# A change to a kernel

A Trainium2 kernel in raw Bass. Each change is traced through the code before it is run; then its result is given, and at the end why.

## The inputs

From the reference program:

~~~python
kernel_name = 'mk_xattn_ffn_d4_seqx_r4_07dc72'
~~~

The reference program's inputs, by name, type and shape:

~~~text
x: float32 [8, 256, 256]
ctx_1024: float32 [8, 256, 256]
itok_SxS2_0_2016: int32 [256, 256]
L0_xattn_igate_w: float32 [8, 768]
L0_xattn_igate_b: float32 [8]
L0_xattn_fgate_w: float32 [8, 768]
L0_xattn_fgate_b: float32 [8]
L0_xattn_rpe: float32 [2017, 256]
L0_xattn_ln_w: float32 [256]
L0_xattn_ln_b: float32 [256]
L0_ffn_w_shared_in: float32 [256, 512]
L0_ffn_w_shared_out: float32 [256, 256]
L0_ffn_w1_shared: float32 [256, 512]
L0_ffn_w2: float32 [8, 256, 256]
L0_ffn_w_gate: float32 [256, 8]
L0_ffn_gate_bias: float32 [8]
L1_xattn_Wq: float32 [256, 256]
L1_xattn_Wkv: float32 [32, 256]
L1_xattn_Wc: float32 [256, 256]
L1_ffn_Wr: float32 [8, 256]
L1_ffn_Wqkv: float32 [8, 256, 384]
L1_ffn_Wo: float32 [8, 128, 256]
L2_xattn_Wk: float32 [256, 256]
L2_xattn_bk: float32 [256]
L2_xattn_Wq: float32 [256, 256]
L2_xattn_bq: float32 [256]
L2_xattn_Wc: float32 [256, 256]
L2_xattn_bc: float32 [256]
L2_ffn_w_router: float32 [256, 16]
L2_ffn_w_fc: float32 [16, 256, 128]
L2_ffn_w_gate: float32 [16, 256, 128]
L2_ffn_w_proj: float32 [16, 128, 256]
L3_xattn_w_q: float32 [256, 256]
L3_xattn_b_q: float32 [256]
L3_xattn_w_kv: float32 [256, 512]
L3_xattn_b_kv: float32 [512]
L3_xattn_w_out: float32 [256, 256]
L3_xattn_b_out: float32 [256]
L3_ffn_w_gate: float32 [256, 16]
L3_ffn_w1: float32 [16, 256, 256]
L3_ffn_w2: float32 [16, 256, 256]
L3_ffn_wc: float32 [16, 256, 256]
~~~

## The kernel

This version passes the check below. Parts that the changes do not touch are left out, as marked.

~~~python
from contextlib import ExitStack
import concourse.bass as bass
from concourse import mybir
P = 128
B, S, D = 8, 256, 256
TT = S // P
KD = D // P
F32 = mybir.dt.float32
BF16 = mybir.dt.bfloat16
I32 = mybir.dt.int32
U32 = mybir.dt.uint32
ALU = mybir.AluOpType
# ... lines 13 to 18 left out
        self.eng, self.sem, self.before, self.planned, self.n = eng, sem, before, planned, 0
    def step(self, instruction, apart=None):
        self.n += 1
        instruction.then_inc(self.sem, 1)
        self.eng.wait_ge(self.sem, self.before + self.n)
        if apart is not None:
            self.eng.sem_inc(apart, 1)
# ... lines 26 to 30 left out
def bc(ap, shape):
    return ap.to_broadcast(shape)
# ... lines 33 to 47 left out
    for _ in range(3):
# ... lines 49 to 91 left out
class Space:
# ... lines 93 to 95 left out
    def sb(self, name, shape, dt=F32):
        return self.ctx.enter_context(self.nc.sbuf_tensor(f"{self.tag}_{name}", shape, dt))
    def sem(self, name):
        self.sems.append(self.nc.alloc_semaphore(name=f"{self.tag}_{name}"))
        return self.sems[-1]
# ... lines 101 to 103 left out
def phase_ffn0(nc, io, X, bank, ident, iota, apart):
    E, H = 8, 256
    with ExitStack() as ctx:
        sp = Space(nc, ctx, "f0")
        sb, sem = sp.sb, sp.sem
# ... lines 109 to 142 left out
        def _(pe):
# ... lines 144 to 146 left out
            def turn(b, last):
# ... lines 148 to 153 left out
                for which in range(2):
                    if which == 1:
                        pe.wait_ge(part_used, b * PARTS + 1)
                    for n in range(4):
                        ps = bank[2 + 2 * which + n // 2]
# ... lines 159 to 186 left out
        def _(act):
            with act.Fori(0, B) as b:
                act.wait_ge(xt_turned, b + 1)
                act.activation(xT[:, :, :].rearrange("p k s -> p (k s)"), bank[0][:, :], ACT.Copy).then_inc(xt_ready, 1)
                act.wait_ge(z_ready, b + 1)
                act.activation(ez[:, :, :], lg[:, :, :], ACT.Exp).then_inc(exp_ready, 1)
                for which in range(2):
                    act.wait_ge(up_done, b * 2 + which + 1)
                    act.activation(gate[:, which, :], bank[2 + 2 * which][:, :], ACT.Silu).then_inc(silu_ready, 1)
        @block.vector
        def _(dve):
# ... lines 198 to 226 left out
            dve.sem_inc(part_used, 1)
# ... lines 228 to 233 left out
HEADS, HD = 16, 16
TERMS = 6
ROWS = TERMS * HD
AUG = 3
# ... lines 238 to 243 stand in the diff
SPLIT = 3
def split_rest(eng, st, src, rest, parts, done, apart):
# ... lines 246 to 249 left out
def phase_attention(nc, io, X, C, CT, PS, ident, iota, apart, layer):
    shared_kv = layer == 1
    KH = 1 if shared_kv else HEADS
    PIECES = {1: ["xT", None, "qp", "kvp", "sc", None, "ohT", "mkv"],
              2: ["xT", None, "qp", "kp", None, None, None, None],
# ... lines 255 to 261 stand in the diff
            if has_a:
                out += [("A", i) for i in A_PIECES[g]]
# ... lines 264 to 273 left out
    class Ring:
        def __init__(self, names, fixed, b):
            self.names, self.fixed, self.b = names, fixed, b
        def bank(self, name):
            return 4 + (self.fixed + self.names.index(name)) % 2
        def filled(self, name):
            return self.b * len(FULL) + self.fixed + self.names.index(name) + 1
        def taken(self, name):
            return self.emptied_before(name) + 1
# ... lines 283 to 286 left out
    apart, apart_pool, apart_sync, apart_pe = apart
    with ExitStack() as ctx:
        sp = Space(nc, ctx, f"a{layer}")
        sb, sem = sp.sb, sp.sem
# ... lines 291 to 300 left out
        xT, oT = sb("xT", [P, KD, S]), sb("oT", [P, KD, S])
        cT = sb("cT", [P, KD, S]) if layer != 2 else None
        qT = sb("qT", [P, KD, S])
        kT = sb("kT", [P, KD, S]) if not shared_kv else sb("kT", [HD, 1, S])
        KP = kT.shape[0]
        q_rest, k_rest = sb("q_rest", [P, KD, S]), sb("k_rest", list(kT.shape))
        q_parts = sb("q_parts", [P, 3, KD, S], BF16)
# ... lines 308 to 320 stand in the diff
            oh, ohT = sb("one_hot", [P, TT, S]), sb("one_hotT", [P, TT, S])
            oh_ready = sem("one_hot_ready")
        weights, const_ready = sem("weights"), sem("constants_ready")
        xn_ready, cT_ready = sem("xn_ready"), sem("cT_ready")
        q_split, k_split = sem("q_split"), sem("k_split")
        stacked = [sem(f"stacked{i}") for i in range(BUFS)]
        nm_split, nm_stacked = sem("nm_split"), sem("nm_stacked")
# ... lines 328 to 335 stand in the diff
        n_weights = {1: 3, 2: 6, 3: 8}[layer]
        Q_READS = 3 if not shared_kv else TERMS
        K_WRITES = 16 * 3 * (1 if shared_kv else KD)
        FILL = 16 * (Q_READS + 1)
        q_dram = nc.dram_tensor(f"a{layer}_q_parts_dram", [BUFS, 3, D, S], BF16, kind="Internal").ap()
        k_dram = nc.dram_tensor(f"a{layer}_k_parts_dram", [BUFS, TERMS, KH * HD, S], BF16, kind="Internal").ap()
        def run(turn, prologue, eng):
            prologue()
            with eng.Fori(0, (B - 2) // BUFS) as three:
                for i in range(BUFS):
                    now, a, f = ((BUFS * three + n, n % BUFS, three + n // BUFS + 1) for n in (i, i + 1, i + 2))
# ... lines 347 to 360 left out
        def _(sync):
# ... lines 362 to 387 left out
            def stack(f):
                b, buf, _ = f
                sync.wait_ge(q_split, b + 1)
# ... lines 391 to 393 left out
                for run_ in Q_RUNS:
                    if shared_kv:
                        for part in range(run_):
                            sync.dma_start(Q[buf][at:at + HD, :, :], q_dram[buf, part].rearrange("(h d) l -> d h l", d=HD)).then_inc(stacked[buf], 16)
                            at += HD
                    else:
                        src = q_dram[buf, 0:run_].rearrange("s (d h) l -> (s d) h l", h=HEADS)
                        sync.dma_start(Q[buf][at:at + run_ * HD, :, :], src).then_inc(stacked[buf], 16)
# ... lines 402 to 414 left out
                sync.dma_start(K[buf][0:ROWS, :, :], k_dram[buf].rearrange("c (d h) l -> (c d) h l", h=KH)).then_inc(stacked[buf], 16)
            def stack_max(a):
                b, par, fill = a
                sync.wait_ge(nm_split, b + 1)
                for s in range(AUG):
                    sync.dma_start(Q[par][ROWS + s:ROWS + s + 1, :, :], nm_parts[:, s:s + 1, :]).then_inc(nm_stacked, 16)
# ... lines 421 to 424 left out
            def turn(now, a, f, ring):
# ... lines 426 to 428 left out
                    stack_max(a)
# ... lines 430 to 444 stand in the diff
                split_q(st, r[0], (0, 0, 1))
                split_q(st, r[1], (1, 1, 1))
                st.end()
            def turn(now, a, f, ring):
                if f:
                    st = Steps(pool, own_p, (now[0] + 2) * SPLIT, SPLIT)
# ... lines 451 to 454 left out
        def _(pe):
            def fill(ring, name):
                if not ring.first_on_bank(name):
                    pe.wait_ge(ring_emptied[ring.bank(name) - 4], ring.emptied_before(name))
                return PS[:, ring.bank(name), :]
            def copied(ring, name):
                pe.wait_ge(ring_emptied[ring.bank(name) - 4], ring.taken(name))
# ... lines 462 to 467 left out
            def front(ring, name, f):
# ... lines 469 to 477 left out
                if name == "v":
                    pe.wait_ge(cT_ready, b + 1)
                    ps = fill(ring, name)
# ... lines 481 to 484 left out
                if name == "kvp":
                    pe.wait_ge(cT_ready, b + 1)
                    ps = fill(ring, name)
# ... lines 488 to 491 left out
                if name == "sc":
                    copied(ring, "qp")
                    ps = fill(ring, name)
# ... lines 495 to 501 left out
                if name == "mkv":
                    copied(ring, "kvp")
                    copied(ring, "ohT")
                    ps = fill(ring, name)
# ... lines 506 to 511 left out
                mm.then_inc(ring_filled, 1)
            def piece_a(ring, i, a):
# ... lines 514 to 517 left out
                ps = fill(ring, ("A", i))
# ... lines 519 to 521 left out
                mm.then_inc(ring_filled, 1)
            def turn_max(ring, a):
                for i in (14, 15):
                    copied(ring, ("A", i))
                ps = fill(ring, "nm")
                for t in range(TT):
                    mm = pe.transpose(ps[0:HEADS, t * P:(t + 1) * P], MX[:, t, :], ident[:, :])
                mm.then_inc(ring_filled, 1)
            def logits(now, g):
# ... lines 531 to 536 stand in the diff
                        mm = pe.matmul(PS[:, 2 * (g % 2) + m, j * S:(j + 1) * S],
# ... lines 538 to 559 stand in the diff
                        front(r[i], name, (i, i, 1))
                for i in range(16):
                    piece_a(r[2], i, (0, 0, 1))
                turn_max(r[2], (0, 0, 1))
            def turn(now, a, f, ring):
                b = now[0]
                for g in range(GROUPS):
                    logits(now, g)
# ... lines 568 to 580 stand in the diff
                for name, tiles in PROJ:
                    ps = fill(ring, name)
                    for t in tiles:
                        for k in range(KD):
                            mm = pe.matmul(ps[:, t * D:(t + 1) * D], oT[:, k, t * P:(t + 1) * P], wo[:, k, :],
                                           start=(k == 0), stop=(k == KD - 1))
                    mm.then_inc(ring_filled, 1)
            run(turn, prologue, pe)
        @block.scalar
        def _(act):
            def take(ring, name, dst, high=None, **how):
                act.wait_ge(ring_filled, ring.filled(name))
                if high is not None:
                    act.activation(high, PS[0:dst.shape[0], ring.bank(name), 0:512 if dst.shape[0] == P else S], ACT.Copy, **how)
                act.activation(dst, PS[0:dst.shape[0], ring.bank(name), 0:512 if dst.shape[0] == P else S], ACT.Copy, **how
                               ).then_inc(ring_emptied[ring.bank(name) - 4], 1)
            def flat(tile):
                return tile[:, :, :].rearrange("p k s -> p (k s)")
            def take_biased(ring, name, dst, high, bias, scale):
                act.wait_ge(ring_filled, ring.filled(name))
# ... lines 601 to 603 left out
                i.then_inc(ring_emptied[ring.bank(name) - 4], 1)
            def front(ring, name, f):
                b = f[0]
                later = not isinstance(b, int) or b > 0
                if name == "xT":
                    take(ring, name, flat(xT))
                    if layer != 2:
                        act.activation(cT[:, :, :], CT[:, :, bass.ds(b * S, S)], ACT.Copy).then_inc(cT_ready, 1)
                if name == "qp":
                    if later:
                        act.wait_ge(q_split, b)
# ... lines 615 to 626 left out
            def take_max(ring, a):
                b = a[0]
                if not (isinstance(b, int) and b == 0):
                    act.wait_ge(nm_split, b)
                    act.wait_ge(nm_stacked, 16 * AUG * b)
                take(ring, "nm", nm[:, :], nm_parts[:, 0, :], scale=-1.0)
# ... lines 633 to 643 stand in the diff
                    act.wait_ge(bias_ready, 1)
                r = start_rings()
# ... lines 646 to 649 left out
            def turn(now, a, f, ring):
                for g in range(GROUPS):
                    exp(now, g)
                    if f and PIECES[g]:
# ... lines 654 to 660 stand in the diff
        def _(dve):
            def emptied(ring, name):
                return ring_emptied[ring.bank(name) - 4]
            def front(st, ring, name, f):
                b = f[0]
                ps = PS[:, ring.bank(name), :]
                if name == "kvp":
                    dve.wait_ge(ring_filled, ring.filled(name))
                    dve.tensor_copy(kvp[:, :, :].rearrange("p t n -> p (t n)"), ps[:, 0:TT * 2 * HD]).then_inc(emptied(ring, name), 1)
                if name == "sc":
                    dve.wait_ge(ring_filled, ring.filled(name))
                    dve.sem_inc(apart, 1)
# ... lines 673 to 678 left out
                    i.then_inc(emptied(ring, name), 1)
                    dve.wait_ge(emptied(ring, name), ring.taken(name))
# ... lines 681 to 684 left out
                if name == "mkv":
                    later = not isinstance(b, int) or b > 0
                    dve.wait_ge(ring_filled, ring.filled(name))
                    if later:
                        dve.wait_ge(k_split, b)
# ... lines 690 to 701 stand in the diff
                name = "mkv" if shared_kv else "kp"
                dve.wait_ge(ring_emptied[ring.bank(name) - 4], ring.taken(name))
                split_rest(dve, st, kT[:, :, :], k_rest[:, :, :], lambda s: k_parts[:, s, :, :], k_split, apart)
            def split_max(st, ring):
                dve.wait_ge(ring_emptied[ring.bank("nm") - 4], ring.taken("nm"))
                split_rest(dve, st, nm[:, :], nm_rest[:, :], lambda s: nm_parts[:, s, :], nm_split, apart)
            FRONT_STEPS = SPLIT + {1: 2 + 1 + 1 + 2, 2: 0, 3: 0}[layer]
            def row_max(ring, i):
                t, h = i // GROUPS, 2 * (i % GROUPS)
                name = ("A", i)
                dve.wait_ge(ring_filled, ring.filled(name))
                dve.tensor_reduce(MX[:, t, h:h + 2], PS[:, ring.bank(name), :].rearrange("p (h m) -> p h m", h=2),
                                  AX.X, ALU.max).then_inc(emptied(ring, name), 1)
            START_STEPS = 3 * LN_STEPS + 2 * FRONT_STEPS + SPLIT
            def prologue():
# ... lines 717 to 719 left out
                for i in range(2):
                    if i:
                        dve.wait_ge(ring_filled, r[0].filled("xT"))
# ... lines 723 to 726 left out
                dve.wait_ge(ring_filled, r[1].filled("xT"))
                layer_norm(dve, st, X, 2 * TT, work, xn, xn_ready, apart)
                for i in range(16):
# ... lines 730 to 736 stand in the diff
                if not a:
                    before -= LN_STEPS + FRONT_STEPS
                st = Steps(dve, own_v, before,
                           BACK_STEPS + (LN_STEPS + FRONT_STEPS) * bool(f) + SPLIT * bool(a))
                for g in range(GROUPS):
# ... lines 742 to 746 left out
                    if f and g == (GROUPS - 1 if shared_kv else SPLIT_K_AT):
                        split_k(st, ring)
                    if a and g == NM_AT:
                        split_max(st, ring)
# ... lines 751 to 761 stand in the diff
                for name, tiles in PROJ:
                    dve.wait_ge(ring_filled, ring.filled(name))
                    for t in tiles:
                        i = dve.tensor_tensor(X[:, b * TT + t, :], PS[:, ring.bank(name), t * D:(t + 1) * D],
                                              X[:, b * TT + t, :], ALU.add)
                    i.then_inc(emptied(ring, name), 1)
# ... lines 768 to 771 left out
        for par in range(2):
# ... lines 773 to 775 left out
def phase_ffn2(nc, io, X, PS, ident, iota, apart, later_than, all_ones):
# ... lines 777 to 779 left out
    apart_v, apart_pool, apart_sync, apart_pe = apart
    with ExitStack() as ctx:
        sp = Space(nc, ctx, "f2")
        sb, sem = sp.sb, sp.sem
# ... lines 784 to 967 left out
def phase_ffn1(nc, io, X, PS, ident, iota, apart):
# ... lines 969 to 975 left out
    apart_v, apart_pool, apart_sync, apart_pe = apart
    with ExitStack() as ctx:
        sp = Space(nc, ctx, "f1")
        sb, sem = sp.sb, sp.sem
# ... lines 980 to 989 left out
        count, ones, slotv, sig = sb("count", [E, S]), sb("ones", [E, S]), sb("slot", [E, S]), sb("sigmoid", [E, S])
# ... lines 991 to 999 left out
        pr, prT, avT = sb("probs", [P, 2, P]), sb("probsT", [P, 2, P]), sb("avT", [P, B * CAP])
# ... lines 1001 to 1167 left out
        def _(dve):
# ... lines 1169 to 1201 left out
            for e in range(E):
# ... lines 1203 to 1218 left out
                dve.tensor_tensor(pr[:, :, :], pr[:, :, :], bc(den[:, :, None], [P, 2, P]), ALU.mult).then_inc(s["scaled"], 1)
# ... lines 1220 to 1224 left out
MH, MHD = 8, 32
MK = P // MHD
HOPS = S + P
def phase_hops(nc, io, X, CT, PS, ident, apart, qT, hop):
    RING = 4
    CH = 16
    apart_v, apart_pool, apart_sync, apart_pe = apart
    with ExitStack() as ctx:
        sp = Space(nc, ctx, "h0")
        sb, sem = sp.sb, sp.sem
# ... lines 1235 to 1257 left out
        def _(pool):
# ... lines 1259 to 1261 left out
            def gather(c, half, peeled):
                if not peeled:
                    wait_apart(pool, s["turned"], 4 * c - 4, apart_pool)
                pool.tensor_copy(idx_now[:, half, :], idx[:, bass.ds(c * CH, CH)]).then_inc(s["idx_ready"], 1)
                wait_apart(pool, s["idx_ready"], c + 1, apart_pool)
                for g in range(4):
                    if not peeled:
                        wait_apart(pool, s["turned"], 4 * c + g - RING + 1, apart_pool)
                    for j in range(4):
                        pool.indirect_dma_start(
                            out=rows[:, g, j, :], out_offset=None, in_=io["L0_xattn_rpe"],
                            in_offset=bass.IndirectOffsetOnAxis(ap=idx_now[:, half, 4 * g + j:4 * g + j + 1], axis=0),
# ... lines 1274 to 1276 left out
            with pool.Fori(1, HOPS // (2 * CH)) as i:
                for half in range(2):
# ... lines 1279 to 1287 stand in the diff
                for k in range(KD):
                    if not (isinstance(n[0], int) and n[0] < 2):
# ... lines 1290 to 1293 left out
            def multiply(n, g, half):
# ... lines 1295 to 1304 left out
                mm.then_inc(s["multiplied"], 1)
# ... lines 1306 to 1317 left out
            last = HOPS // CH
# ... lines 1319 to 1329 stand in the diff
                for k in range(KD):
                    for h in range(MK):
                        r = slice(h * MHD, (h + 1) * MHD)
                        src = qT[r, k, :].rearrange("p (b v) -> p v b", b=B)[:, bass.ds(v0, CH), :]
                        i = act.activation(q_bd[r, half, k, :, h, :], src, ACT.Copy)
# ... lines 1335 to 1337 left out
            def chunk(c, v0, T0, half, build_next=True):
                for g in range(4):
                    act.wait_ge(s["turned"], 4 * c + g + 1)
                    if not (isinstance(c, int) and 4 * c + g < 2):
                        act.wait_ge(s["multiplied"], 4 * c + g - 1)
                    act.activation(rowsT[:, g % 2, 1, :], PS[:, 2 * (g % 2) + 1, :], ACT.Copy).then_inc(s["half1_copied"], 1)
# ... lines 1344 to 1356 left out
        @block.vector
# ... lines 1358 to 1364 stand in the diff
                first = isinstance(c, int) and c == 0
                for g in range(4):
                    dve.wait_ge(s["turned"], 4 * c + g + 1)
                    if not (first and g < 2):
                        dve.wait_ge(s["multiplied"], 4 * c + g - 1)
# ... lines 1370 to 1372 left out
            def take(c, g):
                dve.wait_ge(s["multiplied"], 4 * c + g + 1)
# ... lines 1375 to 1388 left out
def mlstm_heads(nc, io, X, C, CT, PS, ident, identb, apart, qT, hop):
    GATES, FROW = 6, 32
    apart_v, apart_pool, apart_sync, apart_pe = apart
    with ExitStack() as ctx:
        sp = Space(nc, ctx, "m0")
        sb, sem = sp.sb, sp.sem
# ... lines 1395 to 1399 left out
        ones = sb("ones", [MH, S])
# ... lines 1401 to 1426 left out
        def _(pool):
# ... lines 1428 to 1443 left out
            def spread(b, k):
                for n in range(MK):
                    r = slice(n * MHD, (n + 1) * MHD)
                    pool.tensor_copy(qm[r, k, n, :], qT[r, k, bass.ds(b * S, S)]).then_inc(s["qm_ready"], 1)
                pool.wait_ge(s["qm_ready"], MK * (KD * b + k + 1))
            def turn(b, par, last):
                for n in range(MH):
                    pool.wait_ge(s["decay_ready"], b * MH + n + 1)
                    pool.sem_inc(apart_pool, 1)
                    pool.wait_ge(s["summed"], b * MH + n + 1)
                    pool.tensor_tensor(Ct[:, n % 2, :], A[:, n % 2, :], Dd[:, n % 2, :], ALU.mult).then_inc(s["multiplied"], 1)
                    if not last and n % MK == MK - 1:
                        pool.wait_ge(s["multiplied"], b * MH + n + 1)
# ... lines 1457 to 1461 left out
        def _(pe):
# ... lines 1463 to 1467 left out
            def turn_rows(b):
                wait_apart(pe, s["rows_ready"], b + 1, apart_pe)
                for t in range(TT):
                    for n, src in enumerate((g, FG)):
                        mm = pe.transpose(PS[:, 5, (2 * t + n) * MH:(2 * t + n + 1) * MH], src[:, t * P:(t + 1) * P], ident[0:MH, 0:MH])
# ... lines 1473 to 1479 stand in the diff
                    pe.matmul(PS[:, 6 + q, n * MHD:(n + 1) * MHD], Ct[:, n % 2, at:at + P], C[:, bass.ds(b * TT + m, 1), n * MHD:(n + 1) * MHD],
                              start=(at != S), stop=(at != P))
                for q, at, m in parts:
                    mm = pe.matmul(PS[:, 6 + q, D + n:D + n + 1], Ct[:, n % 2, at:at + P], one_col[:, :], start=(at != S), stop=(at != P))
                mm.then_inc(s["pv_done"], 1)
# ... lines 1485 to 1514 left out
        def _(act):
            def keys(b, k):
                act.activation(kT[:, k, :], CT[:, k, bass.ds(b * S, S)], ACT.Copy, scale=float(MHD) ** -0.5).then_inc(s["kT_ready"], 1)
# ... lines 1518 to 1522 left out
            def by_token(b, par):
                act.wait_ge(s["by_token_done"], b + 1)
                ps = PS[:, 5, 0:TT * 2 * MH].rearrange("p (t n e) -> p t n e", t=TT, n=2)
                act.activation(tok[par][:, :, 0, :], ps[:, :, 0, :], ACT.Copy)
                act.activation(tok[par][:, :, 1, :], ps[:, :, 1, :], ACT.Exp, scale=-1.0).then_inc(s["by_token_ready"], 1)
            def turn(b, par, last):
# ... lines 1529 to 1535 stand in the diff
                        if n == 1:
# ... lines 1537 to 1548 left out
        def _(dve):
# ... lines 1550 to 1555 left out
            def rows(st, b, par):
                dve.wait_ge(s["ln_ready"], b + 1)
                st.step(dve.scalar_tensor_tensor(z[:, :], z[:, :], 0.0, a[:, :], ALU.min, ALU.subtract))
                st.step(dve.tensor_tensor_scan(F[:, :], ones[:, :], z[:, :], 0.0, ALU.mult, ALU.add))
# ... lines 1560 to 1562 left out
                dve.tensor_tensor(FG[:, :], G[:, :], F[:, :], ALU.add).then_inc(s["rows_ready"], 1)
            def turn(b, par, last):
# ... lines 1565 to 1571 stand in the diff
                            forget_abs(st, b + 1)
                        if n == 3:
                            rows(st, b + 1, 1 - par)
                dve.wait_ge(s["pv_done"], b * MH + MH)
                st.step(dve.tensor_copy(n1[:, :, :], SUM))
                st.step(dve.scalar_tensor_tensor(n1[:, :, :], n1[:, :, :], -1.0, n1[:, :, :], ALU.mult, ALU.max))
                st.step(dve.tensor_tensor(n1[:, :, :], n1[:, :, :], tok[par][:, :, 1, :], ALU.max))
                st.step(dve.tensor_scalar(n1[:, :, :], n1[:, :, :], 1e-6, None, ALU.add))
# ... lines 1580 to 1586 stand in the diff
                st.step(dve.tensor_tensor(sq[:, :, :, :], h[:, :, :, :], h[:, :, :, :], ALU.mult))
                st.step(dve.tensor_reduce(ve[:, :, :], sq[:, :, :, :], AX.X, ALU.add))
                st.step(dve.tensor_scalar(ve[:, :, :], ve[:, :, :], 1.0 / MHD, LN_EPS, ALU.mult, ALU.add))
                rsqrt(st, dve, ve[:, :, :], y[:, :, :], u[:, :, :])
                st.step(dve.tensor_tensor(h[:, :, :, :], h[:, :, :, :], bc(y[:, :, :, None], full), ALU.mult))
                flat = h[:, :, :, :].rearrange("p t h d -> p t (h d)")
                st.step(dve.tensor_tensor(flat, flat, bc(lnw[:, None, :], [P, TT, D]), ALU.mult))
# ... lines 1594 to 1599 stand in the diff
            dve.wait_ge(s["w1"], 1)
            st = Steps(dve, s["own_v"], 0, ROW_STEPS)
# ... lines 1602 to 1606 left out
def phase_ffn3(nc, io, X, PS, ident, iota, apart, later_than, all_ones, slots_zeroed):
# ... lines 1608 to 1611 left out
    apart_v, apart_pool, apart_sync, apart_pe = apart
    slots_in, slots_out = io["slots_in"], io["slots_out"]
    with ExitStack() as ctx:
        sp = Space(nc, ctx, "f3")
        sb, sem = sp.sb, sp.sem
# ... lines 1617 to 1633 left out
        with ExitStack() as early:
# ... lines 1635 to 1648 left out
            ones = sbe("ones", [P, E])
# ... lines 1650 to 1658 left out
            def _(pe):
                def turn_x(b, par):
                    pe.wait_ge(s["xn_ready"], b + 1)
                    turn_tokens(pe, PS[:, 0, :], xn[par], ident).then_inc(s["xT_turned"], 1)
# ... lines 1663 to 1674 left out
                flat = chosen[:, :, :].rearrange("p t e -> p (t e)")
# ... lines 1676 to 1704 left out
            def _(dve):
# ... lines 1706 to 1730 left out
                flat = lambda x: x[:, :, :].rearrange("p e t -> p (e t)")
# ... lines 1732 to 1812 left out
            def step(j, i, quad, head=False, tail=False):
                par = i % 2
                fixed = isinstance(j, int)
                if not (fixed and j >= NT):
                    up(j, par, fixed and j < 2)
                if not (fixed and not 1 <= j < NT + 1):
                    turn_hidden(j - 1, 1 - par, fixed and j - 1 < 2)
                if not (fixed and j + 1 >= NT):
                    ni = i + 1
                    turn_slots(j + 1, 1 - par, (ni // 2) % 2, (16 * (quad + ni // 4 + 1), fixed and j + 1 < 2))
                if not (fixed and j < 2):
                    down(j - 2, par, fixed and j - 2 < 2)
# ... lines 1825 to 1850 left out
            def step(j, i, quad):
                par = i % 2
                fixed = isinstance(j, int)
                if not (fixed and j >= NT):
                    silu(j, par, fixed and j < 2)
                if not (fixed and not 1 <= j < NT + 1):
                    hidden(j - 1, 1 - par, fixed and j - 1 < 2)
                if not (fixed and j < 2):
                    q, pi = (quad, i - 2) if i >= 2 else (quad - 1, i + 2)
                    output(j - 2, par, pi // 2, None if fixed and j - 2 < 4 else 16 * q)
# ... lines 1861 to 1884 left out
            def step(j, par):
                fixed = isinstance(j, int)
                dve.wait_ge(s["silu_ready"], j + 1)
                if not (fixed and j < 2):
                    dve.wait_ge(s["h_turned"], j - 1)
                dve.tensor_tensor(hid[:, par, :], gate[:, par, :], PS[:, par, H:2 * H], ALU.mult).then_inc(s["hidden_ready"], 1)
                if not (fixed and j + 1 >= NT):
                    copy_slots(j + 1, 1 - par, fixed and j + 1 < 2)
# ... lines 1893 to 1909 left out
def build_phases(nc, io, out, phases):
    with ExitStack() as ctx:
        PS = ctx.enter_context(nc.psum_tensor("banks", [P, 8, 512], F32))
        bank = [PS[:, i, :] for i in range(8)]
        sp = Space(nc, ctx, "all")
        X = sp.sb("x", [P, (B + 1) * TT, D])
        C = sp.sb("ctx", [P, B * TT, D])
        CT = sp.sb("ctxT", [P, KD, B * S])
        ident = sp.sb("ident", [P, P])
# ... lines 1919 to 1923 left out
        apart_pool, apart_sync, apart_pe = sp.sem("pool_apart"), sp.sem("sync_apart"), sp.sem("tensor_apart")
# ... lines 1925 to 2021 left out
~~~

## The check

Each version is built for the chip and then run in the instruction-level simulator with its race detector on. The run must end, and the outputs must be finite and agree with the reference within bounds. A version can fail by a data race, a semaphore race, a deadlock, NaN or inf, wrong values, a read of memory that it has not written, or a refusal by the build. The simulator fills memory that was never written with NaN and refuses most reads of bytes that still belong to an earlier tile.

## Change 1, to the kernel above

~~~diff
--- before.py
+++ after.py
@@ -238,6 +238,8 @@
 Q_RUNS = (3, 2, 1)
 K_RUNS = (3, 2, 1)
 BUFS = 3
+VW = 2 * HD
+QUAD = P // VW
 GROUPS = HEADS // 2
 A_FROM = (0, 3, 7, 11, 14, 16, 16, 16, 16)
 NM_AT, SPLIT_K_AT, NORM_AT = 5, 4, 6
@@ -255,7 +257,7 @@
               3: ["xT", None, "qp", "kp", "v", None, None, None]}[layer]
     A_PIECES = [range(A_FROM[g], A_FROM[g + 1]) for g in range(GROUPS)]
     PROJ = [("pr", (0, 1))] if layer == 2 else [("pr0", (0,)), ("pr1", (1,))]
-    TAIL = ["oT"] + [name for name, _ in PROJ]
+    TAIL = ["back0", "back1", "oT"] + [name for name, _ in PROJ]
     def uses(has_a, has_f):
         out = []
         for g in range(GROUPS):
@@ -308,13 +310,14 @@
         k_parts = sb("k_parts", [KP, 3, kT.shape[1], S], BF16)
         Q = [sb(f"q_stack{i}", [ROWS + AUG, HEADS, S], BF16) for i in range(BUFS)]
         K = [sb(f"k_stack{i}", [ROWS + AUG, KH, S], BF16) for i in range(BUFS)]
-        probs = sb("probs", [P, 2, 2, 2, S])
+        probs = sb("probs", [P, 4, 2, 2, S])
+        sums = sb("weighted_v", [P, HEADS // QUAD, S])
         MX = sb("row_max", [P, TT, HEADS])
         nm, nm_rest = sb("neg_max", [HEADS, S]), sb("neg_max_rest", [HEADS, S])
         nm_parts = sb("neg_max_parts", [HEADS, AUG, S], BF16)
         rec = sb("reciprocal", [P, TT, HEADS])
         att = sb("att", [P, TT, D])
-        V = sb("v", [P, B * TT, KH, HD + 1])
+        V = sb("v", [P, BUFS, TT, KH, VW])
         if shared_kv:
             kvp = sb("kv_proj", [P, TT, 2 * HD])
             top, ix, ixf = sb("top", [P, TT, 8]), sb("ix", [P, TT, 8], U32), sb("ixf", [P, TT])
@@ -328,8 +331,8 @@
         ring_filled = sem("ring_filled")
         ring_emptied = [sem("bank4_emptied"), sem("bank5_emptied")]
         logits_done, exp_done, pv_done = sem("logits_done"), sem("exp_done"), sem("pv_done")
-        att_ready, x_added = sem("att_ready"), sem("x_added")
-        bias_ready = sem("bias_ready")
+        sums_ready, att_ready = sem("sums_ready"), sem("att_ready")
+        bias_ready, v_ready = sem("bias_ready"), sem("v_ready")
         q_out, k_out = sem("q_parts_out"), sem("k_parts_out")
         own_v, own_p = sem("vector_steps"), sem("pool_steps")
         block = ctx.enter_context(nc.Block())
@@ -430,15 +433,17 @@
             run(turn, prologue, sync)
         @block.gpsimd
         def _(pool):
-            for n, ones in enumerate((*(k[ROWS:ROWS + AUG, :, :] for k in K), V[:, :, :, HD:HD + 1])):
+            for n, ones in enumerate((*(k[ROWS:ROWS + AUG, :, :] for k in K), V[:, :, :, :, HD:VW])):
                 pool.memset(ones, 1.0).then_inc(const_ready, 1)
                 pool.wait_ge(const_ready, n + 1)
-            if layer == 2:
-                pool.tensor_copy(V[:, :, :, 0:HD], C[:, :, :].rearrange("p t (h d) -> p t h d", d=HD)).then_inc(const_ready, 1)
-                pool.wait_ge(const_ready, BUFS + 2)
             def split_q(st, ring, f):
                 wait_apart(pool, ring_emptied[ring.bank("qp") - 4], ring.taken("qp"), apart_pool)
                 split_rest(pool, st, qT[:, :, :], q_rest[:, :, :], lambda s: q_parts[:, s, :, :], q_split, apart_pool)
+                if layer == 2:
+                    pool.wait_ge(q_split, f[0] + 1)
+                    pool.sem_inc(apart_pool, 1)
+                    pool.tensor_copy(V[:, f[1], :, :, 0:HD], C[:, bass.ds(f[0] * TT, TT), :].rearrange("p t (h d) -> p t h d", d=HD)
+                                     ).then_inc(v_ready, 1)
             def prologue():
                 st = Steps(pool, own_p, 0, 2 * SPLIT)
                 r = start_rings()
@@ -531,6 +536,8 @@
                 b, par, _ = now
                 if g == 0:
                     pe.wait_ge(nm_stacked, 16 * AUG * b + 16 * AUG)
+                if g >= 2:
+                    pe.wait_ge(exp_done, b * GROUPS + g - 1)
                 for m in range(TT):
                     for j in range(2):
                         h = 2 * g + j
@@ -538,22 +545,23 @@
                                        K[par][:, 0 if shared_kv else h, m * P:(m + 1) * P], Q[par][:, h, :],
                                        start=True, stop=True)
                 mm.then_inc(logits_done, 1)
-            def pv(now, g):
-                b, par, _ = now
-                if g == 0:
-                    pe.wait_ge(att_ready, b)
-                pe.wait_ge(exp_done, b * GROUPS + g + 1)
-                for j in range(2):
-                    h = 2 * g + j
-                    for t in range(TT):
-                        for m in range(TT):
-                            v = V[:, b * TT + m, 0 if shared_kv else h, :]
-                            mm = pe.matmul(PS[:, 6 + t, h * (HD + 1):(h + 1) * (HD + 1)],
-                                           probs[:, g % 2, m, j, t * P:(t + 1) * P], v, start=(m == 0), stop=(m == TT - 1))
+            def pv(now, quad):
+                b = now[0]
+                if quad == 0:
+                    pe.wait_ge(sums_ready, b + 1)
+                if quad == 0 and layer == 2:
+                    pe.wait_ge(v_ready, b + 1)
+                pe.wait_ge(exp_done, b * GROUPS + 2 * quad + 2)
+                for m in range(TT):
+                    for n in range(QUAD):
+                        h = quad * QUAD + n
+                        mm = pe.matmul(PS[n * VW:(n + 1) * VW, 6 + quad // 2, (quad % 2) * S:(quad % 2) * S + S],
+                                       V[:, now[1], m, 0 if shared_kv else h, :], probs[:, (2 * quad + n // 2) % 4, m, n % 2, :],
+                                       start=(m == 0), stop=(m == TT - 1), tile_position=(0, n * VW))
                 mm.then_inc(pv_done, 1)
             def prologue():
                 pe.wait_ge(weights, 16 * n_weights)
-                pe.wait_ge(const_ready, BUFS + 2 if layer == 2 else BUFS + 1)
+                pe.wait_ge(const_ready, BUFS + 1)
                 r = start_rings()
                 for i in range(2):
                     for name in FRONT:
@@ -568,13 +576,19 @@
                     if a:
                         for i in A_PIECES[g]:
                             piece_a(ring, i, a)
-                    if g:
-                        pv(now, g - 1)
+                    if g >= 2 and g % 2 == 0:
+                        pv(now, g // 2 - 1)
                     if f and PIECES[g]:
                         front(ring, PIECES[g], f)
                     if a and g == NM_AT:
                         turn_max(ring, a)
-                pv(now, GROUPS - 1)
+                pv(now, GROUPS // 2 - 1)
+                pe.wait_ge(sums_ready, b + 2)
+                for t in range(TT):
+                    ps = fill(ring, f"back{t}")
+                    for n in range(HEADS // QUAD):
+                        mm = pe.transpose(ps[:, n * P:(n + 1) * P], sums[:, n, t * P:(t + 1) * P], ident[:, :])
+                    mm.then_inc(ring_filled, 1)
                 pe.wait_ge(att_ready, b + 1)
                 turn_tokens(pe, fill(ring, "oT"), att, ident).then_inc(ring_filled, 1)
                 copied(ring, "oT")
@@ -633,11 +647,13 @@
             def exp(now, g):
                 b = now[0]
                 act.wait_ge(logits_done, b * GROUPS + g + 1)
-                act.wait_ge(pv_done, b * GROUPS + max(g - 1, 0))
-                act.activation(probs[:, g % 2, :, :, :].rearrange("p m h s -> p (m h s)"),
+                if g % 2 == 0 and g >= 4:
+                    act.wait_ge(pv_done, b * GROUPS // 2 + g // 2 - 1)
+                act.activation(probs[:, g % 4, :, :, :].rearrange("p m h s -> p (m h s)"),
                                PS[:, 2 * (g % 2):2 * (g % 2) + 2, :].rearrange("p m n -> p (m n)"), ACT.Exp
                                ).then_inc(exp_done, 1)
             def prologue():
+                act.sem_inc(sums_ready, 1)
                 if layer > 1:
                     act.wait_ge(weights, 16 * n_weights)
                     act.activation(bq[:, :], bq[:, :], ACT.Copy, scale=HD ** -0.5).then_inc(bias_ready, 1)
@@ -654,7 +670,8 @@
                         front(ring, PIECES[g], f)
                     if a and g == NM_AT:
                         take_max(ring, a)
-                act.wait_ge(ring_filled, ring.filled("oT"))
+                act.wait_ge(pv_done, (now[0] + 1) * GROUPS // 2)
+                act.activation(flat(sums), PS[:, 6:8, :].rearrange("p n s -> p (n s)"), ACT.Copy).then_inc(sums_ready, 1)
                 take(ring, "oT", flat(oT))
             run(turn, prologue, act)
         @block.vector
@@ -690,12 +707,12 @@
                         dve.wait_ge(k_out, K_WRITES * b)
                     st.step(dve.tensor_copy(kT[:, 0, :], ps[0:HD, 0:S]))
                     st.step(dve.tensor_copy(k_parts[:, 0, 0, :], kT[:, 0, :]))
-                    dve.tensor_copy(V[:, bass.ds(b * TT, TT), 0, 0:HD], ps[:, S:S + TT * HD].rearrange("p (t d) -> p t d", t=TT)
+                    dve.tensor_copy(V[:, f[1], :, 0, 0:HD], ps[:, S:S + TT * HD].rearrange("p (t d) -> p t d", t=TT)
                                     ).then_inc(emptied(ring, name), 1)
                 if name == "v":
                     dve.wait_ge(ring_filled, ring.filled(name))
                     for t in range(TT):
-                        i = dve.tensor_tensor(V[:, b * TT + t, :, 0:HD], ps[:, t * D:(t + 1) * D].rearrange("p (h d) -> p h d", h=HEADS),
+                        i = dve.tensor_tensor(V[:, f[1], t, :, 0:HD], ps[:, t * D:(t + 1) * D].rearrange("p (h d) -> p h d", h=HEADS),
                                               bv[:, :].rearrange("p (h d) -> p h d", h=HEADS), ALU.add)
                     i.then_inc(emptied(ring, name), 1)
             def split_k(st, ring):
@@ -730,7 +747,7 @@
                     row_max(r[2], i)
                 split_max(st, r[2])
                 st.end()
-            BACK_STEPS = 1 + (TT if layer > 1 else 0)
+            BACK_STEPS = TT + (TT if layer > 1 else 0)
             def turn(now, a, f, ring):
                 b = now[0]
                 before = START_STEPS + b * (LN_STEPS + FRONT_STEPS + SPLIT + BACK_STEPS)
@@ -751,11 +768,16 @@
                     if f and g == NORM_AT:
                         dve.wait_ge(ring_filled, ring.filled("xT"))
                         layer_norm(dve, st, X, f[0] * TT + TT, work, xn, xn_ready, apart)
-                dve.wait_ge(pv_done, GROUPS * b + GROUPS)
-                out = PS[:, 6:8, 0:HEADS * (HD + 1)].rearrange("p t (h d) -> p t h d", d=HD + 1)
-                st.step(dve.reciprocal(rec[:, :, :], out[:, :, :, HD]))
-                dve.tensor_tensor(att[:, :, :].rearrange("p t (h d) -> p t h d", d=HD), out[:, :, :, 0:HD],
-                                  bc(rec[:, :, :, None], [P, TT, HEADS, HD]), ALU.mult).then_inc(att_ready, 1)
+                for t in range(TT):
+                    name = f"back{t}"
+                    dve.wait_ge(ring_filled, ring.filled(name))
+                    out = PS[:, ring.bank(name), :].rearrange("p (h d) -> p h d", d=VW)
+                    st.step(dve.reciprocal(rec[:, t, :], out[:, :, HD]))
+                    i = dve.tensor_tensor(att[:, t, :].rearrange("p (h d) -> p h d", d=HD), out[:, :, 0:HD],
+                                          bc(rec[:, t, :, None], [P, HEADS, HD]), ALU.mult)
+                    i.then_inc(emptied(ring, name), 1)
+                dve.wait_ge(emptied(ring, "back1"), ring.taken("back1"))
+                dve.sem_inc(att_ready, 1)
                 if layer > 1:
                     for t in range(TT):
                         st.step(dve.tensor_tensor(X[:, b * TT + t, :], X[:, b * TT + t, :], bo[:, :], ALU.add))
@@ -1279,9 +1301,10 @@
                     gather(2 * i + half, half, False)
         @block.tensor
         def _(pe):
+            pe.sem_inc(s["xT_turned"], 1)
             with pe.Fori(0, B) as b:
                 pe.wait_ge(s["xn_ready"], b + 1)
-                pe.wait_ge(s["qT_ready"], b)
+                pe.wait_ge(s["qT_ready"], b + 1)
                 turn_tokens(pe, PS[:, 6, :], xn, ident).then_inc(s["xT_turned"], 1)
             def turn_rows(n, g):
                 pe.wait_ge(s[f"gathered{g}"], 64 * n[1] + 64)
@@ -1319,11 +1342,12 @@
             multiply((4 * last - 1, last - 1), 3, 1)
         @block.scalar
         def _(act):
+            act.sem_inc(s["qT_ready"], 1)
             with act.Fori(0, B) as b:
-                act.wait_ge(s["xT_turned"], b + 1)
+                act.wait_ge(s["xT_turned"], b + 2)
                 act.activation(qT[:, :, bass.ds(b * S, S)], PS[:, 6, :].rearrange("p (k s) -> p k s", k=KD), ACT.Copy).then_inc(s["qT_ready"], 1)
             act.wait_ge(s["zeroed"], 2)
-            act.wait_ge(s["qT_ready"], B)
+            act.wait_ge(s["qT_ready"], B + 1)
             def build(c, v0, half):
                 if not (isinstance(c, int) and c < 2):
                     act.wait_ge(s["multiplied"], 4 * c - 4)
@@ -1358,7 +1382,7 @@
         def _(dve):
             with dve.Fori(0, B) as b:
                 st = Steps(dve, s["own_v"], b * LN_STEPS, LN_STEPS)
-                dve.wait_ge(s["xT_turned"], b)
+                dve.wait_ge(s["xT_turned"], b + 1)
                 layer_norm(dve, st, X, b * TT, work, xn, s["xn_ready"], apart_v)
                 st.end()
             def chunk(c, half):
@@ -1473,7 +1497,7 @@
                 mm.then_inc(s["by_token_done"], 1)
             def pv(b, n):
                 if n == 0:
-                    pe.wait_ge(s["h_taken"], b)
+                    pe.wait_ge(s["h_taken"], b + 1)
                 pe.wait_ge(s["multiplied"], b * MH + n + 1)
                 parts = [(0, 0, 0), (1, P, 0), (1, S, 1)]
                 for q, at, m in parts:
@@ -1529,7 +1553,8 @@
                 act.wait_ge(s["by_token_ready"], b + 1)
                 for n in range(MH):
                     act.wait_ge(s["decay_done"], b * MH + n + 1)
-                    act.wait_ge(s["multiplied"], b * MH + max(n - 1, 0))
+                    if n >= 2:
+                        act.wait_ge(s["multiplied"], b * MH + n - 1)
                     act.activation(Dd[:, n % 2, 0:S], PS[:, n % 2, 0:S], ACT.Exp, bias=tok[par][:, 0, 0, n:n + 1])
                     act.activation(Dd[:, n % 2, S:HOPS], PS[:, n % 2, S:HOPS], ACT.Exp, bias=tok[par][:, 1, 0, n:n + 1]).then_inc(s["decay_ready"], 1)
                     if not last:
@@ -1565,7 +1590,8 @@
                 st = Steps(dve, s["own_v"], ROW_STEPS + b * (ROW_STEPS + POST_STEPS), POST_STEPS + ROW_STEPS * (not last))
                 for n in range(MH):
                     dve.wait_ge(s["logits_done"], b * MH + n + 1)
-                    dve.wait_ge(s["multiplied"], b * MH + max(n - 1, 0))
+                    if n >= 2:
+                        dve.wait_ge(s["multiplied"], b * MH + n - 1)
                     dve.tensor_tensor(A[:, n % 2, :], PS[:, 2 + n % 2, 0:HOPS], hop[:, :, bass.ds(n * B + b, 1)], ALU.add).then_inc(s["summed"], 1)
                     if not last:
                         if n == 0:
@@ -1580,7 +1606,7 @@
                 st.step(dve.reciprocal(n1[:, :, :], n1[:, :, :]))
                 full = [P, TT, MH, MHD]
                 dve.tensor_tensor(h[:, :, :, :], U, bc(n1[:, :, :, None], full), ALU.mult).then_inc(s["h_taken"], 1)
-                dve.wait_ge(s["h_taken"], b + 1)
+                dve.wait_ge(s["h_taken"], b + 2)
                 st.step(dve.tensor_reduce(mu[:, :, :], h[:, :, :, :], AX.X, ALU.add))
                 st.step(dve.tensor_scalar(mu[:, :, :], mu[:, :, :], 1.0 / MHD, None, ALU.mult))
                 st.step(dve.tensor_tensor(h[:, :, :, :], h[:, :, :, :], bc(mu[:, :, :, None], full), ALU.subtract))
@@ -1594,6 +1620,7 @@
                 st.step(dve.tensor_tensor(flat, flat, bc(lnb[:, None, :], [P, TT, D]), ALU.add))
                 st.step(dve.tensor_tensor(X[:, bass.ds(b * TT, TT), :], X[:, bass.ds(b * TT, TT), :], flat, ALU.add))
                 st.end()
+            dve.sem_inc(s["h_taken"], 1)
             dve.wait_ge(s["weights"], 96)
             dve.wait_ge(s["consts"], 9)
             dve.tensor_scalar(lnw[:, :], lnw[:, :], 1.0, None, ALU.add).then_inc(s["w1"], 1)
~~~

### Trace

1. Hunks in order.
 - Constants: `VW = 32`, `QUAD = 4`.
 - `TAIL` gains "back0", "back1" in the bank 4/5 ring.
 - `probs` goes from 2 to 4 slots; `sums` [128,4,256] is new; `V` becomes [P, BUFS, TT, KH, 32].
 - Semaphores: `x_added` leaves; `sums_ready` and `v_ready` arrive.
 - Pool: ones fill columns 16..31 of V; layer 2 copies C to V once per token block, after `q_split`.
 - PE: logits wait on `exp_done`; `pv` works by quads of heads, V stationary, into banks 6/7 by 32-partition quadrants; transposes of `sums` go to back0/back1.
 - ACT: `exp` uses `g % 4`; `sums` is copied out of banks 6/7.
 - DVE: V indexed by `f[1]`; `BACK_STEPS`; normalisation reads the back banks; `sem_inc(att_ready)`.
 - Hops: `xT_turned` and `qT_ready` start at 1, with waits shifted.
 - mLSTM: `h_taken` starts at 1; `multiplied` waits dropped for n < 2.

2. Layout of `pv`. For quad q and n, h = 4q+n, logits group g = h//2 = 2q + n//2 and j = n%2. The read `probs[:, (2 * quad + n // 2) % 4, m, n % 2, :]` is slot g%4, key tile m, head j. `exp` writes slot g%4 from banks 2*(g%2)+m in (m, j, s) order, so these agree. V is [128 keys, 32], probs [128 keys, 256 queries], output [32, 256]. Partitions 32n match `tile_position=(0, n * VW)`; the column tile is the output's start partition, as the Trainium skill's tensor engine page requires. 256 fp32 columns stay inside a bank.

3. Does `start=(m == 0)` destroy an open group? Order is m=0 for n=0..3, then m=1 for n=0..3, so four groups are open at once in one bank. The Trainium skill's PSUM page says `first_mm` clears bits over the bank times the quadrants written, and groups in different quadrants are independent. Each n owns one quadrant. Quad 1 later clears bits over quad 0's columns, but quad 0 is complete and data is not cleared. The groups survive.

4. Back path. ACT copies banks 6:8, 1024 columns, into flat `sums`: quad 0 at bank 6 column 0, quad 1 at 256, quad 2 at bank 7, so `sums[:, quad, :]` is right. Transposing `sums[:, n, t*P:(t+1)*P]` into columns n*128 puts head h at columns 32h..32h+31, with 16 values and then the sums of probabilities. DVE splits 512 as (16, 32), takes `out[:, :, HD]` = column 16 for the reciprocal and 0:16 for values. Only one tensor input of the multiply is in PSUM; `rec` is SBUF. Column 16 is a ones column by the memset `HD:VW`. Values agree.

5. `exp` slots. Turn b, g=4 reuses slot 0, read by quad 0 (groups 0, 1): it waits `pv_done` >= 4b+1, which is quad 0. g=5 follows on ACT. g=6 waits 4b+2, quad 1. For g=0..3 of turn b+1 the old readers are quads 2 and 3 of turn b; ACT ended turn b with `pv_done` >= `(b + 1) * GROUPS // 2` = 4b+4. All slots are free before writing. The `// 2` on a loop expression rests on the builder's expressions; nothing printed contradicts it.

6. Logits banks. logits(2) overwrites banks 0,1 read by exp(0): waits `exp_done` >= 8b+1. logits(7) waits 8b+6, exp(5) done. logits(0) and (1) of turn b+1 have no new wait, but pv quad 3 of turn b waited 8b+8 on the same PE queue. Closed by `pe.wait_ge(exp_done, b * GROUPS + 2 * quad + 2)`.

7. `sums_ready` counts. Prologue gives 1. pv(0, quad 0) waits 1; ACT's copy in turn 0 gives 2; PE waits 2 before the transposes; pv of turn 1 waits 2, so banks 6/7 are read out first. At b=7: wait 8, then 9. Can the two kinds of increment meet one wait in either order? The ACT copy needs `pv_done`, which needs the wait for 1 to have passed, so no. Rewriting `sums` in turn b+1: ACT passed `take(ring, "oT")` in turn b, and oT is filled after both transposes on PE. Closed.

8. Deadlock at the groups? PE at g=2 issues logits(2) and then waits for exp(1), which needs logits(1). ACT's exp(4) needs pv quad 0 at PE's g=2; exp(6) needs quad 1 at PE's g=4; PE's logits(6) needs exp(4). The last pv needs exp(7), which needs logits(7), already issued. No cycle, and the ring's A pieces need only row maxima.

9. Ring. Uses per turn become 28 (layer 1), 24 (layer 2), 26 (layer 3), two more than before, so parity is kept. PE fill order is back0, back1, oT, pr, as in `TAIL`. oT falls on back0's bank and pr0 on back1's; each fill waits for DVE's `i.then_inc(emptied(ring, name), 1)`. DVE waits `taken("back1")` before `sem_inc(att_ready, 1)`; both att multiplies precede that increment on DVE's FIFO. The removed ACT wait on oT is repeated inside `take`. The next write of `att` follows DVE's wait for pr's fill, itself after PE's reads. How `uses` appends TAIL is left out.

10. DVE steps: two reciprocals go through `st.step`, and `BACK_STEPS` is `TT` plus the two adds for layers above 1. At turn 7 the `before` correction concerns only norm and front steps. Counts agree.

11. V with three buffers. In turn t the block t+2 goes to buffer (t+2)%3, last used by turn t-1. Layers 1 and 3: DVE writes after `ring_filled` for mkv/v, whose matmul follows pv(t-1, 3) on PE, and matmuls complete in order. Layer 2: Pool's copy follows ring_emptied of qp, itself after qp's matmul at g=2 of turn t. Turn 1 overwriting buffer 0 is therefore safe. Reading: layer 2's `v_ready` is 2 after the prologue, and block b's copy is increment b+1, matching the wait. For layers 1 and 3 V's writer increments ring_emptied, on which a later fill of that bank waits, two turns before use. Ones: `const_ready` reaches 4 = `BUFS + 1`, and DVE's columns 0:16 are disjoint from them.

12. Space. Layers 2 and 3: probs +8192, sums +4096, V 17408 to 12288, net +7168 bytes a partition; layer 1 about +12 KB. The total cannot be formed because allocations are left out. `x_added` has no printed use.

13. Hops. `xT_turned`: 1 at start, DVE waits b+1, PE's turn b makes b+2, ACT waits b+2. `qT_ready`: 1, PE waits b+1, ACT makes b+2, final wait B+1 = 9. Bank 6 and xn are protected as before, shifted by one. Every printed wait moved.

14. mLSTM. `h_taken`: 1, PE waits b+1, DVE's multiply makes b+2 and waits b+2. Dropped `multiplied` waits: DVE's n=0,1 of turn b follow `pv_done` >= b*MH of the previous turn, and each pv waited for its multiply, so A is free. ACT's Dd at n=0 needs the multiply of (b-1, 6), at n=1 that of (b-1, 7). ACT's remaining wait is `decay_done` b*MH+n+1; this orders it if PE issues pv(b-1, 6) and pv(b-1, 7) before those decays. PE's turn order (lines 1485 to 1514) is left out, so this stays the one open point, with no printed fault.

15. Weighing: slots, banks, quadrants, counts and step numbers all close. The riskiest new access is `pv` writing banks 6/7 while ACT may still read them, closed by `pe.wait_ge(sums_ready, b + 1)`. Residual risks are ACT's dropped `multiplied` wait, a possible race, and the unseen space total. The forecast is a pass.

Verdict before the run: it passes the check (chance of passing: 77 in 100).

### Result

The version passed the check.

## Why change 1 passed

A near version was refused by the build:

~~~text
AssertionError: a register-held lhsT / LDWEIGHTS address is not supported with float32 operands
  line 596, in _: run(turn, prologue, pe)
  line 350, in run: turn(now, a, f, Ring(FULL, START + i * len(FULL), BUFS * three))
  line 574, in turn: pv(now, g // 2 - 1)
  line 552, in pv: mm = pe.matmul(PS[n * VW:(n + 1) * VW, 6 + quad // 2, (quad % 2) * S:(quad % 2) * S + S],
~~~

From that version to this one (the hunks that bear on the fault; 12 others are left out):

~~~diff
--- before.py
+++ after.py
@@ -318,5 +318,5 @@
         rec = sb("reciprocal", [P, TT, HEADS])
         att = sb("att", [P, TT, D])
-        V = sb("v", [P, B * TT, KH, VW])
+        V = sb("v", [P, BUFS, TT, KH, VW])
         if shared_kv:
             kvp = sb("kv_proj", [P, TT, 2 * HD])
@@ -333,5 +333,5 @@
         logits_done, exp_done, pv_done = sem("logits_done"), sem("exp_done"), sem("pv_done")
         sums_ready, att_ready = sem("sums_ready"), sem("att_ready")
-        bias_ready = sem("bias_ready")
+        bias_ready, v_ready = sem("bias_ready"), sem("v_ready")
         q_out, k_out = sem("q_parts_out"), sem("k_parts_out")
         own_v, own_p = sem("vector_steps"), sem("pool_steps")
@@ -434,13 +434,15 @@
         @block.gpsimd
         def _(pool):
-            for n, ones in enumerate((*(k[ROWS:ROWS + AUG, :, :] for k in K), V[:, :, :, HD:VW])):
+            for n, ones in enumerate((*(k[ROWS:ROWS + AUG, :, :] for k in K), V[:, :, :, :, HD:VW])):
                 pool.memset(ones, 1.0).then_inc(const_ready, 1)
                 pool.wait_ge(const_ready, n + 1)
-            if layer == 2:
-                pool.tensor_copy(V[:, :, :, 0:HD], C[:, :, :].rearrange("p t (h d) -> p t h d", d=HD)).then_inc(const_ready, 1)
-                pool.wait_ge(const_ready, BUFS + 2)
             def split_q(st, ring, f):
                 wait_apart(pool, ring_emptied[ring.bank("qp") - 4], ring.taken("qp"), apart_pool)
                 split_rest(pool, st, qT[:, :, :], q_rest[:, :, :], lambda s: q_parts[:, s, :, :], q_split, apart_pool)
+                if layer == 2:
+                    pool.wait_ge(q_split, f[0] + 1)
+                    pool.sem_inc(apart_pool, 1)
+                    pool.tensor_copy(V[:, f[1], :, :, 0:HD], C[:, bass.ds(f[0] * TT, TT), :].rearrange("p t (h d) -> p t h d", d=HD)
+                                     ).then_inc(v_ready, 1)
             def prologue():
                 st = Steps(pool, own_p, 0, 2 * SPLIT)
@@ -544,6 +548,8 @@
             def pv(now, quad):
                 b = now[0]
-                if quad == 0 and not (isinstance(b, int) and b == 0):
-                    pe.wait_ge(sums_ready, b)
+                if quad == 0:
+                    pe.wait_ge(sums_ready, b + 1)
+                if quad == 0 and layer == 2:
+                    pe.wait_ge(v_ready, b + 1)
                 pe.wait_ge(exp_done, b * GROUPS + 2 * quad + 2)
                 for m in range(TT):
@@ -551,10 +557,10 @@
                         h = quad * QUAD + n
                         mm = pe.matmul(PS[n * VW:(n + 1) * VW, 6 + quad // 2, (quad % 2) * S:(quad % 2) * S + S],
-                                       V[:, b * TT + m, 0 if shared_kv else h, :], probs[:, (2 * quad + n // 2) % 4, m, n % 2, :],
+                                       V[:, now[1], m, 0 if shared_kv else h, :], probs[:, (2 * quad + n // 2) % 4, m, n % 2, :],
                                        start=(m == 0), stop=(m == TT - 1), tile_position=(0, n * VW))
                 mm.then_inc(pv_done, 1)
             def prologue():
                 pe.wait_ge(weights, 16 * n_weights)
-                pe.wait_ge(const_ready, BUFS + 2 if layer == 2 else BUFS + 1)
+                pe.wait_ge(const_ready, BUFS + 1)
                 r = start_rings()
                 for i in range(2):
@@ -701,10 +708,10 @@
                     st.step(dve.tensor_copy(kT[:, 0, :], ps[0:HD, 0:S]))
                     st.step(dve.tensor_copy(k_parts[:, 0, 0, :], kT[:, 0, :]))
-                    dve.tensor_copy(V[:, bass.ds(b * TT, TT), 0, 0:HD], ps[:, S:S + TT * HD].rearrange("p (t d) -> p t d", t=TT)
+                    dve.tensor_copy(V[:, f[1], :, 0, 0:HD], ps[:, S:S + TT * HD].rearrange("p (t d) -> p t d", t=TT)
                                     ).then_inc(emptied(ring, name), 1)
                 if name == "v":
                     dve.wait_ge(ring_filled, ring.filled(name))
                     for t in range(TT):
-                        i = dve.tensor_tensor(V[:, b * TT + t, :, 0:HD], ps[:, t * D:(t + 1) * D].rearrange("p (h d) -> p h d", h=HEADS),
+                        i = dve.tensor_tensor(V[:, f[1], t, :, 0:HD], ps[:, t * D:(t + 1) * D].rearrange("p (h d) -> p h d", h=HEADS),
                                               bv[:, :].rearrange("p (h d) -> p h d", h=HEADS), ALU.add)
                     i.then_inc(emptied(ring, name), 1)
~~~

The place most easily broken is the swap of operands in `pv`. In the earlier passing kernel `probs[:, g % 2, m, j, t * P:(t + 1) * P]`, with indices known at build time, was the stationary operand. `V[:, b * TT + m, ...]`, whose index holds the loop register, was the moving one. After the change V is stationary, and V and `probs` are float32 by the default of `sb`.

The near version kept `V[:, b * TT + m, 0 if shared_kv else h, :]` in that place. Its message states the deciding rule: a register-held `lhsT / LDWEIGHTS` address is not supported with float32 operands. The traceback runs from `run`'s loop turn into `pv`.

This version reads `V[:, now[1], m, 0 if shared_kv else h, :]`. In `run`, the second item is `n % BUFS`, a Python number, so the address is fixed at build time.

Three buffers then replace B blocks, so V must be filled per block: DVE writes `V[:, f[1], ...]` in layers 1 and 3. In layer 2 Pool copies from C and raises `v_ready`, on which PE waits `b + 1`. Turn t fills buffer (t+2)%3, last read in turn t-1. PE fills the bank behind that write only after those matmuls.

On a chip. No chip run of this version is shown, and a pass in the simulator leaves that open.

The trace in hindsight. The forecast was right. Step 11 decided most of it: reuse of the three V buffers, `v_ready` and the ones columns all recount correctly. One clause of step 8 is too broad: the A pieces do not need only row maxima, since `fill` waits for whatever last held the bank, such as xT at g=1, which ACT empties in `take` after exp(0); its conclusion of no cycle still holds. Step 2 matched shapes, slots and partitions but never asked whether the new float32 stationary operand's address was fixed at build time, the rule that stopped the near version; step 15 accordingly named banks 6/7 as the riskiest access. Step 5's `// 2` on a loop expression was a guess, which the build accepted. Step 12's total and step 14's PE order rested on left-out lines: the space fits, and the race detector raised nothing over the dropped `multiplied` wait.

To carry over. When a change makes a former moving operand the stationary one of a float32 matmul, check that its address contains no loop register. If a rotating buffer with a build-time index replaces it, recount who fills each slot and who last read it.
